# A change to a kernel

A Trainium2 kernel in raw Bass. Each change is traced through the code before it is run; then its result is given, and at the end why.

## The inputs

From the reference program:

~~~python
kernel_name = 'mk_adj_preln_d4_adj_r2_574c8e'
~~~

The reference program's inputs, by name, type and shape:

~~~text
x: float32 [4096, 128]
adj: float32 [4096, 4096]
L0_gnn_W: float32 [128, 128]
L0_gnn_a: float32 [64]
L1_gnn_W_self: float32 [128, 128]
L1_gnn_W_neigh: float32 [128, 128]
L2_gnn_W_msg: float32 [128, 128]
L2_gnn_b_msg: float32 [128]
L2_gnn_W_ih: float32 [384, 128]
L2_gnn_W_hh: float32 [384, 128]
L2_gnn_b_ih: float32 [384]
L2_gnn_b_hh: float32 [384]
L3_gnn_embed: float32 [128, 128]
L3_gnn_layer: float32 [256, 128]
L3_gnn_embed_bias: float32 [128]
L3_gnn_layer_bias: float32 [128]
~~~

## The kernel

This version passes the check below. Parts that the changes do not touch are left out, as marked.

~~~python
import concourse.bass as bass
from concourse import mybir
from contextlib import ExitStack
P = 128
N = 4096
D = 128
NT = N // P
TG = 4
NG = NT // TG
GW = TG * P
HEADS = 4
HD = D // HEADS
SPLIT = 1024.0
EPS_LN = 1e-5
EPS_BALL = 1e-7
MAX_TANH = 1.0 - 1e-6
SERIES_BELOW = 0.25
WIDE_SPREAD = 8.0
PIECE_T = NT // 2
PIECE = PIECE_T * P
NPIECE = 2 * NT
NBUF = 3
DVE_PART = PIECE // 2
ONE_FP8 = float(0x38)
PIECES_STATS, PIECES_PROJ, PIECES_SPLIT, PIECES_MAIN = 1, 1, 1, 5
HI = D + HEADS + 1
LO = D + HEADS
OPW = HI + LO
CHUNKS = N // GW
TURNS_START, TURNS_ROWS, TURNS_MASK, TURNS_LOGITS, TURNS_OUT, TURNS_OPERAND = 3, 11, 3, 3, 4, 7
TURNS_HEAD = 4 + TURNS_LOGITS * CHUNKS + 5 + TURNS_OUT * CHUNKS + 1
TURNS_TILE = TURNS_MASK * CHUNKS + HEADS * TURNS_HEAD
TURN_ROWS = TURNS_START
TURN_ATTEND = TURN_ROWS + TURNS_ROWS * NT
TURN_OPERAND = TURN_ATTEND + TURNS_TILE * NT
TURN_END = TURN_OPERAND + TURNS_OPERAND * NT
MASKED = 1e9
M_SELF, M_NEIGH, M_MSG, M_HR, M_HZ, M_HN, M_EMB, M_TOP, M_BOT = range(9)
NM = 9
M_IH = NM
N_RAW = (NM + 3) * D
R_EMB, R_LAY = 0, D
R_COL = 2 * D
N_ROWS = R_COL + 8
W_TOP = 4096.0
def build_graph_stack(nc, x_rows, adj_pieces, proj, consts0, matrices, vectors, p1_rows, out_rows):
    fp32, fp16, u8, u32 = mybir.dt.float32, mybir.dt.float16, mybir.dt.uint8, mybir.dt.uint32
    fp8 = mybir.dt.float8e4
    ALU = mybir.AluOpType
    ACT = mybir.ActivationFunctionType
    AX = mybir.AxisListType
    import math
    SCALE = 1.0 / math.sqrt(HD)
    with ExitStack() as ctx:
        def sb(name, shape, dt):
            return ctx.enter_context(nc.sbuf_tensor(name, shape, dt))
        def sem(name):
            return ctx.enter_context(nc.semaphore(name))
        adj = sb("adj", [P, NT, NT, P], u8)
        x = sb("x", [P, NT, D], fp32)
        hs_a = sb("hs_a", [P, NT, 2, D], fp16)
# ... lines 62 to 87 left out
        def take_words(n):
            at[0] += n
            return region_st[:, at[0] - n:at[0]]
# ... lines 91 to 95 left out
        def work():
            return take_words(GW)
        aT16, msgT, rT, zT, dT, row16, h3T16, z_rows = [work() for _ in range(8)]
# ... lines 99 to 103 left out
        h3T16 = h3T16.bitcast(fp16).rearrange("p (a n) -> p a n", a=2)
        row16 = row16.bitcast(fp16).rearrange("p (a t d) -> p a t d", a=2, t=TG)
        p1_sb = rowbuf[:, 0:GW]
# ... lines 107 to 109 left out
        b3e, b3l = vec[:, R_EMB:R_EMB + D], vec[:, R_LAY:R_LAY + D]
        b_msg = vec[:, R_COL:R_COL + 1]
        b_ih, b_hh = vec[:, R_COL + 1:R_COL + 4], vec[:, R_COL + 4:R_COL + 7]
        def col4(i):
            return scr[:, 4 * i:4 * i + 4]
        def tiles(v):
            return v.rearrange("p (t d) -> p t d", d=D)
        def tile(v, t):
            return v[:, t * D:(t + 1) * D]
        (NRM, CL, LNP, LNM, PP, SER, MASK, AT, KAP) = range(0, 18, 2)
        (NE_Z, NE_H, SSH, SSE, DOT, NE_E, N2, TH, ALF, XY, X2, TT, NUM, DEN, CA, CB, SSZ, SSA, BETA, SSC,
         COEF) = range(18, 39)
        Z_ONLY, H_ONLY, BOTH = (0, 1), (1, 2), (0, 2)
        def pair(i, part):
            return scr[:, 4 * (i + part[0]):4 * (i + part[1])]
        dve_junk = small[:, 80:208].bitcast(u8)
        STEPS_2, STEPS_3 = 59, 49
        y2e, y2l, brz, b_hn = scr[:, 158:159], scr[:, 159:160], scr[:, 160:162], scr[:, 162:163]
        top, w_scale, w_unscale = scr[:, 163:172], scr[:, 172:181], scr[:, 181:190]
        w_unsplit = scr[:, 190:199]
# ... lines 130 to 148 left out
        acc = ctx.enter_context(nc.psum_tensor("acc", [P, 8, GW], fp32))
        agg = acc[:, 0:2, :]
        bank = [acc[:, i, :] for i in range(8)]
        tr16 = bank[2].bitcast(fp16).rearrange("p (a n) -> p a n", a=2)
        S = {n: sem(n) for n in (
# ... lines 154 to 167 left out
        def tile_of(g, t):
            return bass.ds(g * TG + t, 1)
        def group_of(g):
            return bass.ds(g * TG, TG)
        class Steps:
            def __init__(self, eng, s):
                self.eng, self.s, self.base, self.g, self.per, self.k = eng, s, 0, 0, 0, 0
            def loop(self, g, per):
                self.g, self.per, self.k = g, per, 0
            def end(self, trips):
                assert self.k == self.per, (self.k, self.per)
                self.base += trips * self.per
                self.g, self.per, self.k = 0, 0, 0
            def step(self, ins):
                ins.then_inc(self.s, 1)
                self.k += 1
                if not self.per:
                    self.base, self.k = self.base + 1, 0
            def settle(self):
                self.eng.wait_ge(self.s, self.base + self.g * self.per + self.k)
            def link(self, ins):
                self.step(ins)
                self.settle()
        @block.sync
        def _(sp):
# ... lines 193 to 199 left out
            def relay_and_refill(r, n_of, b):
                nxt = (b + 1) % NBUF
                sp.wait_ge(landing[nxt], 16 * r + (32 if nxt == 0 else 16))
                sp.sem_inc(S["landed"], 1)
                sp.wait_ge(S["conv_v"], n_of + 1)
                sp.wait_ge(S["conv_s"], n_of + 1)
                sp.dma_start(stage[:, b, :], adj_pieces[bass.ds(n_of + NBUF, 1)].rearrange("a p n -> p (a n)")
                             if not isinstance(n_of, int) else adj_pieces[n_of + NBUF]).then_inc(landing[b], 16)
            rounds = (NPIECE - NBUF) // NBUF
            with sp.Fori(0, rounds) as r:
# ... lines 210 to 235 left out
            sp.sem_inc(S["p1_out"], 16)
            with sp.Fori(0, NG) as g:
                sp.wait_ge(S["p1_ready"], g + 1)
                sp.dma_start(p1_rows[:, group_of(g), :], tiles(p1_sb)).then_inc(S["p1_out"], 16)
            sp.wait_ge(S["p1_out"], 16 * NG + 16)
            sp.wait_ge(S["uT_full"], NG)
            def fetch_p1(g):
                buf = p1_in[:, bass.ds(g % 2 * GW, GW)] if not isinstance(g, int) else p1_in[:, g % 2 * GW:(g % 2 + 1) * GW]
                sp.dma_start(tiles(buf), p1_rows[:, group_of(g), :]).then_inc(S["p1_in"], 16)
            def store(g):
                sp.wait_ge(S["x4_ready"], g + 1)
                sp.dma_start(out_rows[:, group_of(g), :], x[:, group_of(g), :]).then_inc(S["out_done"], 16)
            fetch_p1(0)
            sp.wait_ge(S["p1_in"], 16)
# ... lines 250 to 258 left out
        def _(dve):
            v = nc.vector
            me = Steps(dve, S["dve_step"])
            def copy(dst, src):
                return v.tensor_scalar(dst, src, 1.0, None, ALU.mult)
            def convert(n):
                dve.wait_ge(S["landed"], n + 1)
                adj_flat = adj[:].rearrange("p i j n -> p (i j n)")
                src = region_st[:, bass.ds((n % NBUF) * PIECE, DVE_PART)]
                v.tensor_scalar(adj_flat[:, bass.ds(n * PIECE, DVE_PART)], src, ONE_FP8, None, ALU.mult).then_inc(S["conv_v"], 1)
            def anchor():
                v.memset(small[:, 50:51], 0.0)
            def statistics(g):
                anchor()
                for t in range(TG):
                    me.step(v.bn_stats(st[:, t, :], x[:, tile_of(g, t), :].rearrange("p a d -> p (a d)")))
                me.settle()
                anchor()
                for t in range(TG):
                    me.step(v.bn_aggr(mv[:, t, :], st[:, t, :]))
                me.settle()
                me.step(copy(mean[:, group_of(g)].rearrange("p (t a) -> p t a", a=1), mv[:, :, 0:1]))
                v.tensor_scalar(rs[:, group_of(g)].rearrange("p (t a) -> p t a", a=1), mv[:, :, 1:2], EPS_LN,
                                1.0 / SPLIT ** 2, ALU.add, ALU.mult).then_inc(S["ve_ready"], 1)
            def normalised(g, dst, steps=True):
                for t in range(TG):
                    last = v.tensor_scalar(dst(t), x[:, tile_of(g, t), :].rearrange("p a d -> p (a d)"),
                                           mean[:, tile_of(g, t)],
                                           rs[:, tile_of(g, t)], ALU.subtract, ALU.mult)
                    if steps and t < TG - 1:
                        me.step(last)
                return last
# ... lines 291 to 307 left out
            me.end(NG)
            dve.wait_ge(S["rs_ready"], NG)
            def early_rows(g):
                normalised(g, lambda t: xn_early[:, bass.ds(g % 2, 1), t, :].rearrange("p a d -> p (a d)")
                           if not isinstance(g, int) else xn_early[:, g % 2, t, :], steps=False).then_inc(S["xn0_ready"], 1)
            early_rows(0)
            with dve.Fori(1, NG) as g:
# ... lines 315 to 327 left out
            me.step(v.tensor_tensor(wide, wide, rden[:, 4:5], ALU.max))
            v.tensor_scalar(shift, extall[:, 0:4], -SCALE, math.log(SPLIT), ALU.mult, ALU.add).then_inc(S["shift_ready"], 1)
            n0 = NG * (PIECES_STATS + PIECES_PROJ)
            dve.wait_ge(S["w_ready"], HEADS)
            me.step(v.memset(op0[:, :, D + HEADS:HI], 1.0))
            dve.wait_ge(S["whi_ready"], 1)
            v.tensor_tensor(op0[:, :, HI + D:OPW], w[:], op0[:, :, D:D + HEADS], ALU.subtract).then_inc(S["wlo_ready"], 1)
            with dve.Fori(0, NG) as g:
                y = xp[:, group_of(g), :]
# ... lines 337 to 343 left out
                v.tensor_tensor(op0[:, group_of(g), HI:HI + D], y, op0[:, group_of(g), 0:D],
                                ALU.subtract).then_inc(S["op0_ready"], 1)
            n1 = n0 + NG * PIECES_SPLIT
            def attend(g, n):
# ... lines 348 to 367 left out
                operand(g, 0, xn, hs_a)
            def operand(g, count, xnew, hs):
                dve.wait_ge(S["rs_ready"], g + NG + count + 1)
                normalised(g, lambda t: xnew[:, t, :]).then_inc(S["xnew_ready"], 1)
                dve.wait_ge(S["hi_ready"], g + count + 1)
                dve.wait_ge(S["xnew_ready"], g + count + 1)
                v.scalar_tensor_tensor(hs[:, group_of(g), 1, :], xnew, 0.0, hs[:, group_of(g), 0, :],
                                       ALU.max, ALU.subtract).then_inc(S["hs_ready"], 1)
                dve.wait_ge(S["hs_ready"], g + count + 1)
            with dve.Fori(0, NG - 1) as g:
                me.loop(g, 4 + 2 * TG + 1 + TG - 1)
# ... lines 379 to 381 left out
            def general_attention():
                turn = S["turn"]
                def row_of(v3, i):
                    return v3[:, bass.ds(i, 1), :].rearrange("p a d -> p (a d)")
                def tile_statistics(i, at, scale):
                    dve.wait_ge(turn, at)
                    anchor()
                    v.bn_stats(gst, row_of(x, i)).then_inc(turn, 1)
                    dve.wait_ge(turn, at + 1)
                    anchor()
                    v.bn_aggr(gmv, gst).then_inc(turn, 1)
                    dve.wait_ge(turn, at + 2)
                    v.tensor_scalar(grs, gmv[:, 1:2], EPS_LN, scale, ALU.add, ALU.mult).then_inc(turn, 1)
                    dve.wait_ge(turn, at + 4)
                    v.tensor_scalar(gxn, row_of(x, i), gmv[:, 0:1], grs, ALU.subtract, ALU.mult).then_inc(turn, 1)
                dve.wait_ge(turn, 2)
                copy(wa, bank[0][:, 0:2 * HEADS]).then_inc(turn, 1)
# ... lines 399 to 453 left out
                with dve.Fori(0, NT) as i:
# ... lines 455 to 460 left out
                    dve.wait_ge(turn, at + 6)
                    v.scalar_tensor_tensor(lo, gxn, 0.0, hi, ALU.max, ALU.subtract).then_inc(turn, 1)
                dve.wait_ge(turn, TURN_END + 1)
            me.link(v.tensor_reduce(odd, deg[:], AX.X, ALU.min))
# ... lines 465 to 498 left out
            v.memset(small[:, 51:52], 0.0).then_inc(S["w16_ready"], 1)
            def low_aggregate(g, count):
                dve.wait_ge(S["aThi_ready"], g + count + 1)
                src = agg[:, bass.ds((g + count) % 2, 1), :].rearrange("p a n -> p (a n)")
                v.scalar_tensor_tensor(aT16[:, 1, :], src, 1.0 / SPLIT, aT16[:, 0, :], ALU.mult,
                                       ALU.subtract).then_inc(S["aT_ready"], 1)
            with dve.Fori(0, NG) as g:
                me.loop(g, TG + 1 + 2 * TG + 1 + (TG - 1))
# ... lines 507 to 518 left out
            C = col4
            def artanh_start(part):
                nrm, (clipped, floored) = pair(NE_Z, part), (pair(CL, part), pair(NRM, part))
                me.step(v.tensor_scalar(floored, nrm, EPS_BALL, None, ALU.max))
                v.tensor_scalar(clipped, nrm, EPS_BALL, MAX_TANH, ALU.max, ALU.min).then_inc(S["ln_in"], 1)
            def artanh_series(part, count):
                clipped, square, series = pair(CL, part), pair(PP, part), pair(SER, part)
                dve.wait_ge(S["ln_in"], count)
                me.link(v.tensor_tensor(square, clipped, clipped, ALU.mult))
                me.step(v.reciprocal(pair(KAP, part), pair(NRM, part)))
                me.link(v.tensor_scalar(series, square, 1.0 / 11, None, ALU.mult))
                for k in (9, 7, 5, 3):
                    me.link(v.scalar_tensor_tensor(series, series, 1.0 / k, square, ALU.add, ALU.mult))
                me.step(v.scalar_tensor_tensor(series, series, 1.0, clipped, ALU.add, ALU.mult))
                me.step(v.tensor_scalar(pair(MASK, part), clipped, SERIES_BELOW, None, ALU.is_lt))
            def artanh_finish(part, count):
                series, at = pair(SER, part), pair(AT, part)
                dve.wait_ge(S["ln_out"], count)
                me.link(v.tensor_tensor(at, pair(LNP, part), pair(LNM, part), ALU.subtract))
                me.link(v.scalar_tensor_tensor(series, at, -0.5, series, ALU.mult, ALU.add))
                me.link(v.tensor_tensor(series, series, pair(MASK, part), ALU.mult))
                me.link(v.scalar_tensor_tensor(at, at, 0.5, series, ALU.mult, ALU.add))
                me.link(v.tensor_tensor(pair(KAP, part), at, pair(KAP, part), ALU.mult))
            def dots(e_tiles, bias, scale):
                for t in range(TG):
                    me.step(v.tensor_tensor_reduce(out=tile(dve_junk, t), in0=e_tiles(t), in1=bias, scale=scale,
                                                   scalar=0.0, op0=ALU.mult, op1=ALU.add, accum_out=C(DOT)[:, t:t + 1]))
            def exp_argument(kappa):
                me.link(v.tensor_tensor(C(N2), C(NE_E), kappa, ALU.mult))
                v.tensor_scalar(C(N2), C(N2), EPS_BALL, None, ALU.max).then_inc(S["th_in"], 1)
            def sum_coefficients(kappa, th_count, y2):
                dve.wait_ge(S["th_in"], th_count)
                me.link(v.reciprocal(C(ALF), C(N2)))
                me.link(v.tensor_tensor(C(ALF), C(ALF), kappa, ALU.mult))
                dve.wait_ge(S["th_out"], th_count)
                me.link(v.tensor_tensor(C(ALF), C(ALF), C(TH), ALU.mult))
                me.step(v.tensor_tensor(C(XY), C(ALF), C(DOT), ALU.mult))
                me.link(v.tensor_tensor(C(X2), C(ALF), C(ALF), ALU.mult))
                me.step(v.tensor_scalar(C(TT), C(XY), 2.0, 1.0, ALU.mult, ALU.add))
                me.link(v.tensor_tensor(C(X2), C(X2), C(SSE), ALU.mult))
                me.step(v.scalar_tensor_tensor(C(NUM), C(TT), y2, C(ALF), ALU.add, ALU.mult))
                me.step(v.scalar_tensor_tensor(C(DEN), C(X2), y2, C(TT), ALU.mult, ALU.add))
                me.link(v.tensor_scalar(C(CB), C(X2), -1.0, 1.0, ALU.mult, ALU.add))
                me.link(v.tensor_scalar(C(DEN), C(DEN), EPS_BALL, None, ALU.max))
                me.link(v.reciprocal(C(DEN), C(DEN)))
                me.step(v.tensor_tensor(C(CA), C(NUM), C(DEN), ALU.mult))
                me.link(v.tensor_tensor(C(CB), C(CB), C(DEN), ALU.mult))
            def ball_rows(e_tiles, bias):
                for t in range(TG):
                    me.step(v.tensor_scalar(tile(z_rows, t), e_tiles(t), C(CA)[:, t:t + 1], None, ALU.mult))
                me.settle()
                for t in range(TG):
                    last = v.scalar_tensor_tensor(tile(z_rows, t), bias, C(CB)[:, t:t + 1], tile(z_rows, t), ALU.mult, ALU.add)
                    if t < TG - 1:
                        me.step(last)
                last.then_inc(S["z_ready"], 1)
            def layer2(a, b, c):
                A, B, E = a is not None, b is not None, c is not None
                if A:
                    low_aggregate(a, NG)
                if B:
                    dve.wait_ge(S["row16hi_ready"], b + 1)
                    v.scalar_tensor_tensor(row16[:, 1, :, :], tiles(dT), 0.0, row16[:, 0, :, :], ALU.max,
                                           ALU.subtract).then_inc(S["row16_ready"], 1)
                part = BOTH if B and E else H_ONLY if B else Z_ONLY
                if E:
                    dve.wait_ge(S["nrmz_ready"], c + 1)
                if B:
                    dve.wait_ge(S["nrmh_ready"], b + 1)
                if B or E:
                    count = b + 1 if B else NG + 1
                    artanh_start(part)
                if B:
                    me.step(copy(ssh[:, group_of(b)], C(SSH)))
                if B or E:
                    artanh_series(part, count)
                if A:
                    me.step(v.tensor_tensor(dT, hT16[:, 0, :], hT16[:, 1, :], ALU.add))
                if B or E:
                    artanh_finish(part, count)
                if E:
                    v.tensor_scalar(C(COEF), pair(KAP, Z_ONLY), SPLIT, None, ALU.mult).then_inc(S["coef_ready"], 1)
                if A:
                    dve.wait_ge(S["gates_full"], a + 1)
                    dve.wait_ge(S["rz_ready"], a + 1)
                    me.link(v.scalar_tensor_tensor(rT, bank[7], b_hn, rT, ALU.add, ALU.mult))
                    v.scalar_tensor_tensor(rT, rT, w_unsplit[:, M_HN:M_HN + 1], bank[6], ALU.mult,
                                           ALU.add).then_inc(S["t_ready"], 1)
                    dve.wait_ge(S["n_ready"], a + 1)
                    me.link(v.scalar_tensor_tensor(dT, dT, 1.0 / SPLIT, rT, ALU.mult, ALU.subtract))
                    me.link(v.tensor_tensor(zT, zT, dT, ALU.mult))
                    v.tensor_tensor(zT, zT, rT, ALU.add).then_inc(S["u_ready"], 1)
                if E:
                    dve.wait_ge(S["bhi_ready"], c + 1)
                    v.tensor_tensor(hs_a[:, group_of(c), 1, :], tiles(z_rows), hs_a[:, group_of(c), 0, :],
                                    ALU.subtract).then_inc(S["hs_ready"], 1)
                if B:
                    dve.wait_ge(S["sqe_ready"], b + 1)
                    dots(lambda t: tile(bank[3], t), b3e, w_unsplit[:, M_EMB:M_EMB + 1])
                    dve.wait_ge(S["nrme_ready"], b + 1)
                    exp_argument(pair(KAP, H_ONLY))
                if A:
                    dve.wait_ge(S["uT_full"], a + 1)
                    v.tensor_tensor(x[:, group_of(a), :], x[:, group_of(a), :], tiles(bank[7]), ALU.add).then_inc(S["x3_ready"], 1)
                    dve.wait_ge(S["x3_ready"], a + 1)
                    statistics(a)
                if B:
                    sum_coefficients(pair(KAP, H_ONLY), b + 1, y2e)
                    me.link(v.tensor_scalar(C(CA), C(CA), w_unsplit[:, M_EMB:M_EMB + 1], None, ALU.mult))
                if A:
                    dve.wait_ge(S["rs_ready"], a + 3 * NG + 1)
                    normalised(a, lambda t: tile(dT, t)).then_inc(S["xnew_ready"], 1)
                if E:
                    dve.wait_ge(S["hs_ready"], c + 2 * NG + 1)
                if B:
                    ball_rows(lambda t: tile(bank[3], t), b3e)
            layer2(0, None, None)
            layer2(1, 0, None)
            with dve.Fori(2, NG) as g:
                me.loop(g - 2, STEPS_2)
                layer2(g, g - 1, g - 2)
            me.end(NG - 2)
            layer2(None, NG - 1, NG - 2)
            layer2(None, None, NG - 1)
            with dve.Fori(0, NG) as g:
                me.loop(g, STEPS_3)
                low_aggregate(g, 2 * NG)
                dve.wait_ge(S["norms_full"], g + 1)
                copy(C(SSA), bank[5][:, 0:TG]).then_inc(S["ssa_ready"], 1)
                dve.wait_ge(S["nrmh_ready"], g + NG + 1)
                v.tensor_scalar(C(N2), C(NE_H), EPS_BALL, None, ALU.max).then_inc(S["th_in"], 1)
                dve.wait_ge(S["th_in"], g * 2 + NG + 1)
                me.link(v.reciprocal(C(BETA), C(N2)))
                dve.wait_ge(S["th_out"], g * 2 + NG + 1)
                me.link(v.tensor_tensor(C(BETA), C(BETA), C(TH), ALU.mult))
                me.step(v.tensor_scalar(C(COEF), C(BETA), w_unscale[:, M_BOT:M_BOT + 1], None, ALU.mult))
                me.link(v.tensor_tensor(C(SSC), C(BETA), C(BETA), ALU.mult))
                me.link(v.tensor_tensor(C(SSC), C(SSC), C(SSA), ALU.mult))
                v.tensor_tensor(C(SSC), C(SSC), ssh[:, group_of(g)], ALU.add).then_inc(S["ssc_ready"], 1)
                dve.wait_ge(S["p1_in"], g * 16 + 16)
                dve.wait_ge(S["p2_full"], g + 1)
                def vrow(t):
                    return tile(dT, t)
                for t in range(TG):
                    last = v.scalar_tensor_tensor(vrow(t), tile(bank[3], t), C(COEF)[:, t:t + 1],
# ... lines 664 to 677 left out
                dve.wait_ge(S["z_ready"], g + NG + 1)
                v.tensor_tensor(x[:, group_of(g), :], x[:, group_of(g), :], tiles(z_rows), ALU.add).then_inc(S["x4_ready"], 1)
                dve.wait_ge(S["x4_ready"], g + 1)
            me.end(NG)
        @block.gpsimd
        def _(pool):
            q = nc.gpsimd
            def power(dst, src, half):
                return q.tensor_tensor(dst, src, half, ALU.pow)
            pool.wait_ge(S["consts_set"], 1)
            def inverse_deviation(g, count):
                pool.wait_ge(S["ve_ready"], g + count + 1)
                power(rs[:, group_of(g)], rs[:, group_of(g)], mhalf).then_inc(S["rs_ready"], 1)
            with pool.Fori(0, NG) as g:
                inverse_deviation(g, 0)
# ... lines 693 to 708 left out
            def norm_h(g):
                pool.wait_ge(S["ssh_ready"], g + 1)
                power(col4(NE_H), col4(SSH), phalf).then_inc(S["nrmh_ready"], 1)
            def norm_e(g, count):
                pool.wait_ge(S["sqe_ready"], g + count + 1)
                power(col4(NE_E), col4(SSE), phalf).then_inc(S["nrme_ready"], 1)
            def norm_z(g):
                pool.wait_ge(S["sqz_ready"], g + 1)
                power(col4(NE_Z), col4(SSZ), phalf).then_inc(S["nrmz_ready"], 1)
            inverse_deviation(0, 3 * NG)
            with pool.Fori(1, NG) as g:
# ... lines 720 to 726 left out
            with pool.Fori(0, NG) as g:
                pool.wait_ge(S["ssa_ready"], g + 1)
                power(col4(NE_H), col4(SSA), phalf).then_inc(S["nrmh_ready"], 1)
                pool.wait_ge(S["ssc_ready"], g + 1)
                power(col4(NE_Z), col4(SSC), phalf).then_inc(S["nrmz_ready"], 1)
                norm_e(g, NG)
        @block.scalar
        def _(act):
            a = nc.scalar
            def convert(n):
                act.wait_ge(S["landed"], n + 1)
                adj_flat = adj[:].rearrange("p i j n -> p (i j n)")
                a.activation(adj_flat[:, bass.ds(n * PIECE + DVE_PART, PIECE - DVE_PART)],
                             region_st[:, bass.ds((n % NBUF) * PIECE + DVE_PART, PIECE - DVE_PART)], ACT.Copy,
                             scale=ONE_FP8).then_inc(S["conv_s"], 1)
            def relu_rows_T(g):
                act.wait_ge(S["tr0_full"], g + 1)
                dst = hT_early[:, bass.ds(g % 2, 1), :].rearrange("p a n -> p (a n)") if not isinstance(g, int) else hT_early[:, g % 2, :]
                a.activation(dst, bank[4], ACT.Relu, scale=1.0 / SPLIT).then_inc(S["hT0_ready"], 1)
            def projections(g):
                act.wait_ge(S["xp_full"], g + 1)
                for half in range(2):
                    b = bank[5 + half][:, 0:2 * (D + HEADS)].rearrange("p (t c) -> p t c", c=D + HEADS)
                    a.activation(xp[:, bass.ds(g * TG + 2 * half, 2), :], b[:, :, 0:D], ACT.Copy)
                    last = a.activation(w[:, bass.ds(g * TG + 2 * half, 2), :], b[:, :, D:D + HEADS], ACT.Copy)
                last.then_inc(S["xp_read"], 1)
# ... lines 753 to 762 left out
            for h in range(HEADS):
                wh = w[:, :, h:h + 1].rearrange("p t a -> p (t a)")
                a.activation(wh, wh, ACT.Exp, bias=shift[:, h:h + 1], scale=SCALE).then_inc(S["w_ready"], 1)
            act.wait_ge(S["w_ready"], HEADS)
            a.copy(op0[:, :, D:D + HEADS], w[:]).then_inc(S["whi_ready"], 1)
            n0 = NG * (PIECES_STATS + PIECES_PROJ)
            with act.Fori(0, NG) as g:
                act.wait_ge(S["y_ready"], g + 1)
                a.copy(op0[:, group_of(g), 0:D], xp[:, group_of(g), :]).then_inc(S["hi0_ready"], 1)
                convert(g + n0)
            def high_part(g, cnt, src, hs, func):
                act.wait_ge(S["xnew_ready"], g + cnt + 1)
                a.activation(hs[:, group_of(g), 0, :], src, func).then_inc(S["hi_ready"], 1)
            n1 = n0 + NG * PIECES_SPLIT
            with act.Fori(0, NG) as g:
# ... lines 778 to 780 left out
            def own_rows_T(g, cnt):
                act.wait_ge(S["pre_tr"], g + cnt + 1)
                a.activation(hT16, tr16, ACT.Copy).then_inc(S["pre_hT"], 1)
            def high_aggregate(g, cnt, square):
                act.wait_ge(S["agg_full"], g + cnt + 1)
                src = agg[:, bass.ds((g + cnt) % 2, 1), :].rearrange("p a n -> p (a n)")
                if square:
                    a.activation(msgT, src, ACT.Square, scale=1.0 / SPLIT)
                a.activation(aT16[:, 0, :], src, ACT.Copy, scale=1.0 / SPLIT).then_inc(S["aThi_ready"], 1)
            def square_sums(src, sums, scale=1.0):
                for t in range(TG):
                    last = a.activation(tile(junk8, t), src(t), ACT.Square, scale=scale, accum_out=sums[:, t:t + 1])
                return last
            def logarithms(part, n):
                act.wait_ge(S["ln_in"], n)
                a.activation(pair(LNP, part), pair(CL, part), ACT.Ln, bias=1.0)
                a.activation(pair(LNM, part), pair(CL, part), ACT.Ln, bias=1.0, scale=-1.0).then_inc(S["ln_out"], 1)
            def tanh_of(n):
                act.wait_ge(S["th_in"], n)
                a.activation(col4(TH), col4(N2), ACT.Tanh).then_inc(S["th_out"], 1)
            act.wait_ge(S["flag_ready"], 1)
            general = act.value_load(flag, min_val=0, max_val=1)
            with act.If(general > 0):
                with act.Fori(0, NT) as i:
                    for h in range(HEADS):
                        k = CHUNKS * TURNS_MASK + h * TURNS_HEAD + 4 + CHUNKS * TURNS_LOGITS + 2
                        act.wait_ge(S["turn"], i * TURNS_TILE + (TURN_ATTEND + k))
                        a.activation(logits, logits, ACT.Exp, bias=gmax, accum_out=gden).then_inc(S["turn"], 1)
                act.wait_ge(S["turn"], TURN_END + 1)
            with act.Fori(0, NG) as g:
                own_rows_T(g, 0)
                high_aggregate(g, 0, False)
                high_part(g, NG, tiles(dT), hs_b, ACT.Relu)
            def layer2(s, b, c):
                A, B, E = s is not None, b is not None, c is not None
                if A:
                    if not (isinstance(s, int) and s == 0):
                        act.wait_ge(S["u_ready"], s)
                    own_rows_T(s, NG)
                    high_aggregate(s, NG, False)
                if B:
                    act.wait_ge(S["xnew_ready"], b + 2 * NG + 1)
                    a.activation(row16[:, 0, :, :], tiles(dT), ACT.Relu).then_inc(S["row16hi_ready"], 1)
                if E:
                    act.wait_ge(S["z_ready"], c + 1)
                    square_sums(lambda t: tile(z_rows, t), col4(SSZ)).then_inc(S["sqz_ready"], 1)
                if B:
                    act.wait_ge(S["row16_ready"], b + 1)
                    a.activation(dT, dT, ACT.Relu).then_inc(S["relu_ready"], 1)
                    act.wait_ge(S["relu_ready"], b + 1)
                    square_sums(lambda t: tile(dT, t), col4(SSH), 1.0 / SPLIT).then_inc(S["ssh_ready"], 1)
                if A:
                    act.wait_ge(S["msg_full"], s + 1)
                    a.activation(msgT, bank[6], ACT.Relu, bias=b_msg, scale=w_unscale[:, M_MSG:M_MSG + 1]).then_inc(S["msg_ready"], 1)
                if B or E:
                    logarithms(BOTH if B and E else H_ONLY if B else Z_ONLY, b + 1 if B else NG + 1)
                if B:
                    act.wait_ge(S["h3_tr"], b + 1)
                    a.activation(h3T16, tr16, ACT.Copy).then_inc(S["h3T_ready"], 1)
                if E:
                    act.wait_ge(S["coef_ready"], c + 1)
                    act.wait_ge(S["sqz_ready"], c + 1)
                    for t in range(TG):
                        r = tile(z_rows, t)
                        last = a.activation(r, r, ACT.Copy, scale=col4(COEF)[:, t:t + 1])
                    last.then_inc(S["zs_ready"], 1)
                    act.wait_ge(S["zs_ready"], c + 1)
                    a.activation(hs_a[:, group_of(c), 0, :], tiles(z_rows), ACT.Copy).then_inc(S["bhi_ready"], 1)
                if A:
                    act.wait_ge(S["gates_full"], s + 1)
                    a.activation(rT, bank[4], ACT.Sigmoid, bias=brz[:, 0:1], scale=w_unsplit[:, M_HR:M_HR + 1])
                    a.activation(zT, bank[5], ACT.Sigmoid, bias=brz[:, 1:2], scale=w_unsplit[:, M_HZ:M_HZ + 1]).then_inc(S["rz_ready"], 1)
                if B:
                    act.wait_ge(S["emb_full"], b + 1)
                    square_sums(lambda t: tile(bank[3], t), col4(SSE), w_unsplit[:, M_EMB:M_EMB + 1]).then_inc(S["sqe_ready"], 1)
                if A:
                    act.wait_ge(S["t_ready"], s + 1)
                    a.activation(rT, rT, ACT.Tanh, bias=b_ih[:, 2:3]).then_inc(S["n_ready"], 1)
                if B:
                    act.wait_ge(S["top_full"], b + 1)
                    act.wait_ge(S["p1_out"], b * 16 + 16)
                    a.activation(p1_sb, bank[4], ACT.Copy, scale=w_unsplit[:, M_TOP:M_TOP + 1]).then_inc(S["p1_ready"], 1)
                    tanh_of(b + 1)
            act.wait_ge(S["w16_ready"], 1)
            layer2(0, None, None)
            layer2(1, 0, None)
            with act.Fori(2, NG) as g:
                layer2(g, g - 1, g - 2)
            layer2(None, NG - 1, NG - 2)
            layer2(None, None, NG - 1)
            with act.Fori(0, NG) as g:
                high_aggregate(g, 2 * NG, True)
                tanh_of(g * 2 + NG + 1)
                act.wait_ge(S["v_ready"], g + 1)
                square_sums(lambda t: tile(dT, t), col4(SSE)).then_inc(S["sqe_ready"], 1)
                logarithms(Z_ONLY, g + NG + 2)
                tanh_of(g * 2 + NG + 2)
        @block.tensor
        def _(pe):
            mm = nc.tensor.matmul
            adj8 = adj[:].bitcast(fp8)
            def transposes(src, dst):
                for t in range(TG):
                    last = nc.tensor.transpose(dst[:, t * D:(t + 1) * D], src(t), ident[:])
                return last
            def per_tile(srcT, weights, dst):
                for t in range(TG):
                    last = mm(dst[:, t * D:(t + 1) * D], srcT[:, t * D:(t + 1) * D], weights, start=True, stop=True)
                return last
            pe.wait_ge(S["proj_in"], 16)
# ... lines 891 to 893 left out
            for g in range(NG):
                pe.wait_ge(S["xn0_ready"], g + 1)
                transposes(lambda t: xn_early[:, g % 2, t, :], bank[4]).then_inc(S["tr0_full"], 1)
                pe.wait_ge(S["hT0_ready"], g + 1)
                if g:
# ... lines 899 to 917 left out
            def split_transposes(src):
                for part in range(2):
                    for t in range(TG):
                        last = nc.tensor.transpose(tr16[:, part, t * D:(t + 1) * D], src(part, t), ident16[:])
                return last
            def rows_times(srcT, m, dst):
                for t in range(TG):
                    for part, other in ((0, 0), (0, 1), (1, 0)):
                        last = mm(tile(dst, t), srcT[:, part, t * D:(t + 1) * D], w16[:, other, m, :],
                                  start=(part + other == 0), stop=(part == 1))
                return last
            def matrix_times(m, srcT, dst, stop=True):
                for other, part in ((0, 0), (0, 1), (1, 0)):
                    last = mm(dst, w16[:, other, m, :], srcT[:, part, :], start=(part + other == 0), stop=(stop and other == 1))
                return last
            def own_transposes(s):
                c = s % NG
                if s == 0:
                    pe.wait_ge(S["w16_ready"], 1)
                hs = hs_a if s < NG else hs_b
                split_transposes(lambda part, t: hs[:, c * TG + t, part, :]).then_inc(S["pre_tr"], 1)
            def own_self(s):
                pe.wait_ge(S["pre_hT"], s + 1)
                if s:
                    pe.wait_ge(S["xnew_ready"], s + NG)
                else:
                    pe.wait_ge(S["w16_ready"], 1)
                rows_times(hT16, M_SELF, bank[4]).then_inc(S["l1_self"], 1)
            def neighbours(s):
                pe.wait_ge(S["aT_ready"], s + 1)
                rows_times(aT16, M_NEIGH, bank[3]).then_inc(S["l1_neigh"], 1)
            def hidden_gates(s):
                pe.wait_ge(S["pre_hT"], s + 1)
                if s > NG:
                    pe.wait_ge(S["rz_ready"], s - NG)
                    pe.wait_ge(S["x3_ready"], s - NG)
                    if s > NG + 1:
                        pe.wait_ge(S["p1_ready"], s - NG - 1)
                else:
                    pe.wait_ge(S["hs_ready"], 2 * NG)
                matrix_times(M_HR, hT16, bank[4], stop=False)
                matrix_times(M_HZ, hT16, bank[5], stop=False)
                matrix_times(M_HN, hT16, bank[7])
            def message(s):
                pe.wait_ge(S["aT_ready"], s + 1)
                if s > NG:
                    pe.wait_ge(S["t_ready"], s - NG)
                matrix_times(M_MSG, aT16, bank[6]).then_inc(S["msg_full"], 1)
            def message_gates(s):
                pe.wait_ge(S["msg_ready"], s - NG + 1)
                mm(bank[4], tile(w_ih, 0), msgT, start=False, stop=True)
                mm(bank[5], tile(w_ih, 1), msgT, start=False, stop=True)
                mm(bank[6], tile(w_ih, 2), msgT, start=True, stop=True).then_inc(S["gates_full"], 1)
            def update_back(s):
                pe.wait_ge(S["u_ready"], s - NG + 1)
                for t in range(TG):
                    last = nc.tensor.transpose(tile(bank[7], t), tile(zT, t), ident[:])
                last.then_inc(S["uT_full"], 1)
            def new_transposes(s):
                pe.wait_ge(S["row16_ready"], s - NG + 1)
                split_transposes(lambda part, t: row16[:, part, t, :]).then_inc(S["h3_tr"], 1)
            def embed(s):
                pe.wait_ge(S["h3T_ready"], s - NG + 1)
                if s > NG:
                    pe.wait_ge(S["z_ready"], s - NG)
                rows_times(h3T16, M_EMB, bank[3]).then_inc(S["emb_full"], 1)
            def own_part(s):
                if s > NG:
                    pe.wait_ge(S["p1_ready"], s - NG)
                if s + 1 < 2 * NG:
                    pe.wait_ge(S["rz_ready"], s - NG + 2)
                rows_times(h3T16, M_TOP, bank[4]).then_inc(S["top_full"], 1)
            def norms(s):
                pe.wait_ge(S["aT_ready"], s + 1)
                for t in range(TG):
                    last = mm(bank[5][:, t:t + 1], tile(msgT, t), ones_col, start=True, stop=True)
                last.then_inc(S["norms_full"], 1)
            def bottom(s):
                if s == 2 * NG:
                    pe.wait_ge(S["z_ready"], NG)
                rows_times(aT16, M_BOT, bank[3]).then_inc(S["p2_full"], 1)
            own = {1: {44: own_transposes, 56: own_self}, 2: {62: own_transposes}, 3: {}}
            after = {1: {8: neighbours},
                     2: {1: hidden_gates, 8: message, 15: message_gates},
                     3: {6: norms, 9: bottom}}
            late = {11: new_transposes, 24: embed, 32: own_part}
            back = {54: update_back}
            final = {42: update_back, 45: new_transposes, 46: embed, 47: own_part}
            pe.wait_ge(S["acc_read"], NG)
            pe.wait_ge(S["odd_ready"], 1)
            mm(bank[0][0:1, 0:1], odd, ones_col, start=True, stop=True).then_inc(S["odd_sum"], 1)
            pe.wait_ge(S["flag_ready"], 1)
            general = pe.value_load(flag, min_val=0, max_val=1)
            with pe.If(general > 0):
                turn = S["turn"]
                pe.wait_ge(turn, 1)
                mm(bank[0][:, 0:2 * HEADS], gw[:, D:2 * D], gw[:, 2 * D:2 * D + 2 * HEADS], start=True, stop=True).then_inc(turn, 1)
                with pe.Fori(0, NT) as i:
                    at = i * TURNS_ROWS + TURN_ROWS
                    pe.wait_ge(turn, at + 6)
                    nc.tensor.transpose(bank[0][:, 0:D], gxn, ident[:]).then_inc(turn, 1)
                    pe.wait_ge(turn, at + 9)
                    mm(bank[1][:, 0:D], tile(pT, 0), gw[:, 0:D], start=True, stop=True).then_inc(turn, 1)
                with pe.Fori(0, NT) as i:
                    at = i * TURNS_TILE + TURN_ATTEND
                    for c in range(CHUNKS):
                        pe.wait_ge(turn, at + (c * TURNS_MASK + 1))
                        for t in range(TG):
                            last = mm(tile(bank[0], t), a16[:, t * P:(t + 1) * P], ident16[:], start=True, stop=True)
                        last.then_inc(turn, 1)
                    for h in range(HEADS):
                        k = CHUNKS * TURNS_MASK + h * TURNS_HEAD
                        pe.wait_ge(turn, at + (k + 2))
                        mm(bank[1][:, 0:1], tile(pT, 0), wa[:, HEADS + h:HEADS + h + 1],
                           start=True, stop=True).then_inc(turn, 1)
# ... lines 1033 to 1036 left out
                        for c in range(CHUNKS):
                            pe.wait_ge(turn, at + (k + c * TURNS_OUT))
                            transposes(lambda t: logits[:, (c * TG + t) * P:(c * TG + t + 1) * P], bank[3]).then_inc(turn, 1)
                            pe.wait_ge(turn, at + (k + c * TURNS_OUT + 2))
                            for t in range(TG):
# ... lines 1042 to 1045 left out
            for s in range(3 * NG):
# ... lines 1047 to 1051 left out
                for k in range(2 * NT):
# ... lines 1053 to 1063 left out
                    if c == 0 and jt % TG == 0 and part == 0:
                        pe.wait_ge(S["hs_ready"], (layer - 1) * NG + jt // TG + 1)
                    last = mm(dst, hs[:, jt, part, :], adj8[:, c * TG:(c + 1) * TG, jt, :],
                              start=(k == 0), stop=(k == 2 * NT - 1))
# ... lines 1068 to 1070 left out
def kernel(**inputs):
# ... lines 1072 to 1096 left out
    args = [nc.dram_tensor(k, a.shape, _mybir.dt.from_np(a.dtype), kind="ExternalInput").ap() for k, a in arrays.items()]
    p1 = nc.dram_tensor("p1_rows", (P, NT, D), _mybir.dt.float32, kind="Internal").ap()
    out = nc.dram_tensor("out_rows", (P, NT, D), _mybir.dt.float32, kind="ExternalOutput").ap()
# ... lines 1100 to 1103 left out
~~~

## The check

Each version is built for the chip and then run in the instruction-level simulator with its race detector on. The run must end, and the outputs must be finite and agree with the reference within bounds. A version can fail by a data race, a semaphore race, a deadlock, NaN or inf, wrong values, a read of memory that it has not written, or a refusal by the build. The simulator fills memory that was never written with NaN and refuses most reads of bytes that still belong to an earlier tile.

## Change 1, to the kernel above

~~~diff
--- before.py
+++ after.py
@@ -577,16 +577,21 @@
                 if A:
                     low_aggregate(a, NG)
                 if B:
+                    dve.wait_ge(S["rs_ready"], b + 3 * NG + 1)
+                    normalised(b, lambda t: tile(dT, t)).then_inc(S["xnew_ready"], 1)
+                if E:
+                    ball_rows(lambda t: tile(bank[3], t), b3e)
+                if B:
                     dve.wait_ge(S["row16hi_ready"], b + 1)
                     v.scalar_tensor_tensor(row16[:, 1, :, :], tiles(dT), 0.0, row16[:, 0, :, :], ALU.max,
                                            ALU.subtract).then_inc(S["row16_ready"], 1)
                 part = BOTH if B and E else H_ONLY if B else Z_ONLY
+                count = b + 1 if B else NG + 1
                 if E:
                     dve.wait_ge(S["nrmz_ready"], c + 1)
                 if B:
                     dve.wait_ge(S["nrmh_ready"], b + 1)
                 if B or E:
-                    count = b + 1 if B else NG + 1
                     artanh_start(part)
                 if B:
                     me.step(copy(ssh[:, group_of(b)], C(SSH)))
@@ -594,11 +599,6 @@
                     artanh_series(part, count)
                 if A:
                     me.step(v.tensor_tensor(dT, hT16[:, 0, :], hT16[:, 1, :], ALU.add))
-                if B or E:
-                    artanh_finish(part, count)
-                if E:
-                    v.tensor_scalar(C(COEF), pair(KAP, Z_ONLY), SPLIT, None, ALU.mult).then_inc(S["coef_ready"], 1)
-                if A:
                     dve.wait_ge(S["gates_full"], a + 1)
                     dve.wait_ge(S["rz_ready"], a + 1)
                     me.link(v.scalar_tensor_tensor(rT, bank[7], b_hn, rT, ALU.add, ALU.mult))
@@ -608,10 +608,10 @@
                     me.link(v.scalar_tensor_tensor(dT, dT, 1.0 / SPLIT, rT, ALU.mult, ALU.subtract))
                     me.link(v.tensor_tensor(zT, zT, dT, ALU.mult))
                     v.tensor_tensor(zT, zT, rT, ALU.add).then_inc(S["u_ready"], 1)
+                if B or E:
+                    artanh_finish(part, count)
                 if E:
-                    dve.wait_ge(S["bhi_ready"], c + 1)
-                    v.tensor_tensor(hs_a[:, group_of(c), 1, :], tiles(z_rows), hs_a[:, group_of(c), 0, :],
-                                    ALU.subtract).then_inc(S["hs_ready"], 1)
+                    v.tensor_scalar(C(COEF), pair(KAP, Z_ONLY), SPLIT, None, ALU.mult).then_inc(S["coef_ready"], 1)
                 if B:
                     dve.wait_ge(S["sqe_ready"], b + 1)
                     dots(lambda t: tile(bank[3], t), b3e, w_unsplit[:, M_EMB:M_EMB + 1])
@@ -622,16 +622,15 @@
                     v.tensor_tensor(x[:, group_of(a), :], x[:, group_of(a), :], tiles(bank[7]), ALU.add).then_inc(S["x3_ready"], 1)
                     dve.wait_ge(S["x3_ready"], a + 1)
                     statistics(a)
+                if E:
+                    dve.wait_ge(S["bhi_ready"], c + 1)
+                    v.tensor_tensor(hs_a[:, group_of(c), 1, :], tiles(z_rows), hs_a[:, group_of(c), 0, :],
+                                    ALU.subtract).then_inc(S["hs_ready"], 1)
                 if B:
                     sum_coefficients(pair(KAP, H_ONLY), b + 1, y2e)
                     me.link(v.tensor_scalar(C(CA), C(CA), w_unsplit[:, M_EMB:M_EMB + 1], None, ALU.mult))
-                if A:
-                    dve.wait_ge(S["rs_ready"], a + 3 * NG + 1)
-                    normalised(a, lambda t: tile(dT, t)).then_inc(S["xnew_ready"], 1)
                 if E:
                     dve.wait_ge(S["hs_ready"], c + 2 * NG + 1)
-                if B:
-                    ball_rows(lambda t: tile(bank[3], t), b3e)
             layer2(0, None, None)
             layer2(1, 0, None)
             with dve.Fori(2, NG) as g:
@@ -821,6 +820,9 @@
                 if B:
                     act.wait_ge(S["xnew_ready"], b + 2 * NG + 1)
                     a.activation(row16[:, 0, :, :], tiles(dT), ACT.Relu).then_inc(S["row16hi_ready"], 1)
+                if A:
+                    act.wait_ge(S["msg_full"], s + 1)
+                    a.activation(msgT, bank[6], ACT.Relu, bias=b_msg, scale=w_unscale[:, M_MSG:M_MSG + 1]).then_inc(S["msg_ready"], 1)
                 if E:
                     act.wait_ge(S["z_ready"], c + 1)
                     square_sums(lambda t: tile(z_rows, t), col4(SSZ)).then_inc(S["sqz_ready"], 1)
@@ -830,13 +832,24 @@
                     act.wait_ge(S["relu_ready"], b + 1)
                     square_sums(lambda t: tile(dT, t), col4(SSH), 1.0 / SPLIT).then_inc(S["ssh_ready"], 1)
                 if A:
-                    act.wait_ge(S["msg_full"], s + 1)
-                    a.activation(msgT, bank[6], ACT.Relu, bias=b_msg, scale=w_unscale[:, M_MSG:M_MSG + 1]).then_inc(S["msg_ready"], 1)
+                    act.wait_ge(S["gates_full"], s + 1)
+                    a.activation(rT, bank[4], ACT.Sigmoid, bias=brz[:, 0:1], scale=w_unsplit[:, M_HR:M_HR + 1])
+                    a.activation(zT, bank[5], ACT.Sigmoid, bias=brz[:, 1:2], scale=w_unsplit[:, M_HZ:M_HZ + 1]).then_inc(S["rz_ready"], 1)
+                if B:
+                    act.wait_ge(S["h3_tr"], b + 1)
+                    a.activation(h3T16, tr16, ACT.Copy).then_inc(S["h3T_ready"], 1)
+                if A:
+                    act.wait_ge(S["t_ready"], s + 1)
+                    a.activation(rT, rT, ACT.Tanh, bias=b_ih[:, 2:3]).then_inc(S["n_ready"], 1)
                 if B or E:
                     logarithms(BOTH if B and E else H_ONLY if B else Z_ONLY, b + 1 if B else NG + 1)
                 if B:
-                    act.wait_ge(S["h3_tr"], b + 1)
-                    a.activation(h3T16, tr16, ACT.Copy).then_inc(S["h3T_ready"], 1)
+                    act.wait_ge(S["emb_full"], b + 1)
+                    square_sums(lambda t: tile(bank[3], t), col4(SSE), w_unsplit[:, M_EMB:M_EMB + 1]).then_inc(S["sqe_ready"], 1)
+                    act.wait_ge(S["top_full"], b + 1)
+                    act.wait_ge(S["p1_out"], b * 16 + 16)
+                    a.activation(p1_sb, bank[4], ACT.Copy, scale=w_unsplit[:, M_TOP:M_TOP + 1]).then_inc(S["p1_ready"], 1)
+                    tanh_of(b + 1)
                 if E:
                     act.wait_ge(S["coef_ready"], c + 1)
                     act.wait_ge(S["sqz_ready"], c + 1)
@@ -846,21 +859,6 @@
                     last.then_inc(S["zs_ready"], 1)
                     act.wait_ge(S["zs_ready"], c + 1)
                     a.activation(hs_a[:, group_of(c), 0, :], tiles(z_rows), ACT.Copy).then_inc(S["bhi_ready"], 1)
-                if A:
-                    act.wait_ge(S["gates_full"], s + 1)
-                    a.activation(rT, bank[4], ACT.Sigmoid, bias=brz[:, 0:1], scale=w_unsplit[:, M_HR:M_HR + 1])
-                    a.activation(zT, bank[5], ACT.Sigmoid, bias=brz[:, 1:2], scale=w_unsplit[:, M_HZ:M_HZ + 1]).then_inc(S["rz_ready"], 1)
-                if B:
-                    act.wait_ge(S["emb_full"], b + 1)
-                    square_sums(lambda t: tile(bank[3], t), col4(SSE), w_unsplit[:, M_EMB:M_EMB + 1]).then_inc(S["sqe_ready"], 1)
-                if A:
-                    act.wait_ge(S["t_ready"], s + 1)
-                    a.activation(rT, rT, ACT.Tanh, bias=b_ih[:, 2:3]).then_inc(S["n_ready"], 1)
-                if B:
-                    act.wait_ge(S["top_full"], b + 1)
-                    act.wait_ge(S["p1_out"], b * 16 + 16)
-                    a.activation(p1_sb, bank[4], ACT.Copy, scale=w_unsplit[:, M_TOP:M_TOP + 1]).then_inc(S["p1_ready"], 1)
-                    tanh_of(b + 1)
             act.wait_ge(S["w16_ready"], 1)
             layer2(0, None, None)
             layer2(1, 0, None)
@@ -998,11 +996,11 @@
                 rows_times(aT16, M_BOT, bank[3]).then_inc(S["p2_full"], 1)
             own = {1: {44: own_transposes, 56: own_self}, 2: {62: own_transposes}, 3: {}}
             after = {1: {8: neighbours},
-                     2: {1: hidden_gates, 8: message, 15: message_gates},
+                     2: {1: hidden_gates, 6: message, 11: message_gates},
                      3: {6: norms, 9: bottom}}
-            late = {11: new_transposes, 24: embed, 32: own_part}
-            back = {54: update_back}
-            final = {42: update_back, 45: new_transposes, 46: embed, 47: own_part}
+            late = {15: new_transposes, 26: embed, 32: own_part}
+            back = {44: update_back}
+            final = {36: update_back, 45: new_transposes, 46: embed, 47: own_part}
             pe.wait_ge(S["acc_read"], NG)
             pe.wait_ge(S["odd_ready"], 1)
             mm(bank[0][0:1, 0:1], odd, ones_col, start=True, stop=True).then_inc(S["odd_sum"], 1)
~~~

### Trace

1. Diff in order.
   - DVE `layer2`: `normalised(...)` into `dT` (`rs_ready`, `xnew_ready`) moves from A's end to B's start, index b.
   - `ball_rows` (bank 3, `CA`, `CB`, `z_rows`, `z_ready`) moves from B's end to E's start.
   - `count` is hoisted.
   - `artanh_finish` and `COEF` move behind the GRU arithmetic.
   - The `hs_a` low part (`bhi_ready`, `hs_ready`) moves behind `statistics(a)`.
   - ACT: `msgT`, the sigmoids and the tanh move earlier; `p1_sb` and `tanh_of` move before the `z_rows` scaling and `bhi_ready`.
   - PE: slots become message 6, message_gates 11, new_transposes 15, embed 26, update_back 44, final update_back 36.

2. Counting: NG = 8. Does `STEPS_2 = 59` still hold? In the loop A, B and E are all present, so moving 3 steps of `normalised` and 7 of `ball_rows` between branches leaves the sum at the passing version's 59. Outside the loop `per` is 0 and each step advances `base`. The `count` value for layer2(0, None, None) is unused there.

3. `normalised(b)`. At g=2 it handles b=1 and waits `rs_ready >= 26`. Pool gives that from `ve_ready`, signalled by `statistics(1)` one trip earlier, which is when a was 1. The first use is layer2(1,0,None) with 25; the last is layer2(None,7,6) with 32, from `statistics(7)`. ACT waits `xnew_ready` at b+17, and increments still come in order. PE's only wait on it, in `own_self`, stays in layer 1.

4. `dT` lifetime. Could the new write hit a live reader? The last trip's reads of `dT` are the GRU links, settled. ACT's Relu and square sums of the earlier `dT` finished before `nrmh_ready`. In the new trip ACT reads `dT`, DVE waits `row16hi_ready`, ACT relus in place after `row16_ready`, `ssh_ready` feeds pool, and DVE waits `nrmh_ready` before `me.step(v.tensor_tensor(dT, hT16...` overwrites it. That closes it. Its own read-after-write, `dT` used in the third GRU op, follows `me.link(... rT ...)`, which settles all earlier steps. The skill's warning that the per-op DRAIN does not make DVE read-after-write safe is thereby met.

5. `ball_rows` for c. At g=2 it uses `CA`, `CB` of layer2(1,0,None), where b was 0 = c. Their last writes are `me.link`s, so settled. No `CA` write intervenes. Bank 3 still holds embed(0): the next embed, for index 1, has `pe.wait_ge(S["z_ready"], s - NG)` = 1, met by this `ball_rows`. `square_sums` of bank 3 for the next index waits `emb_full`, so ACT and DVE do not share the bank there; `dots` waits `sqe_ready`. Does the one-trip delay starve embed? `ball_rows(0)` stands before anything in trip 2 that needs embed(1); no cycle.

6. `z_rows`. Writing c+1 requires the readers of c to be done: ACT's scaled copy and high part precede `bhi_ready`, and DVE's subtraction precedes its wait `hs_ready >= c + 2*NG + 1`. Both occur in the trip before. ACT's `SSZ` and square sums wait `z_ready`; the in-place scale waits `coef_ready` and `sqz_ready`. Closed.

7. Scratch. `LNP`, `LNM` and `CL`: DVE waits `ln_out` in the same trip before the next `artanh_start`. `SER` and `MASK`, left as unsettled steps, are covered by the next link whether A is present or not. `COEF` of the next trip follows `bhi_ready`. `SSE` is rewritten only after `emb_full(b+1)`, which follows `z_ready(b)`, hence after `sum_coefficients(b-1)`. Pool's branch order is partly unseen, but the arrivals remain z squares, then h squares, then e squares, then `ve_ready`, as before.

8. ACT against DVE in one trip, say s=4, b=3, c=2.
   - ACT: u_ready 4, aggregate, row16 high, msg, z squares, h squares, sigmoids, h3T, tanh, logs, e squares, p1, `tanh_of`, scaling, bhi.
   - DVE: aggregate low, normalised, `ball_rows`, row16 low, `ln_in`, GRU to `u_ready`, `ln_out`, `coef`, `sqe`, `th_in`, uT/x3/statistics, bhi, `th_out`.
   - The tanh needs `t_ready`, which DVE gives after `ln_in` and `rz_ready`; logs need `ln_in`, already given; `tanh_of` needs `th_in`, which needs `sqe_ready`, earlier on ACT. `bhi` follows `tanh_of`, and DVE waits for it only after `th_in`. No cycle.

9. PE against them. message(6) needs `aT_ready`; message_gates(11) needs `msg_ready`, which follows only row16 high. new_transposes(15) needs `row16_ready`; embed(26) needs `h3T_ready`, behind `gates_full` from 11 and `h3_tr` from 15. own_part(32) needs `rz_ready`, given. update_back(44) needs `u_ready`, with no later PE dependency. Bank 2 is safe: own_transposes at 62 comes after embed, which waited `h3T_ready`; new_transposes comes after hidden_gates, which waited `pre_hT`. Bank 4: own_part waits the sigmoids, hidden_gates waits `p1_ready`. Bank 6: message waits `t_ready`. Bank 7: hidden_gates waits `x3_ready`. `msgT`, `zT` and `h3T16` have their PE readers ahead of a later signalled PE instruction; the skill gives matmuls in-order completion.

10. End of layer 2. The dispatch of `late` and `final` is left out; the indices fit running `final` in s=16. With the natural reading that jt = k//2, the aggregate waits `hs_ready >= 22` (c=5) at k=40. That signal now comes after `uT_full 8`, so a final update_back at 42 would hang; it is now 36. It also needs `top_full 7` from own_part at 32. Both precede 40. c=6 is needed at k=48: layer2(None,7,6) needs new_transposes, embed and own_part at 45, 46, 47, with embed's `z_ready 7` given by `ball_rows(6)` at its start. c=7 at k=56 needs no further PE work. `bottom` needs `z_ready 8`, given in the last call.

11. Remaining places. `rT` and `hT16` rewrites by ACT stand behind `u_ready`, `row16` high behind the preceding trip's `h3_tr`. No operand is new, and no allocation changes.

12. No fault was found. The riskiest move is `hs_ready` behind `uT_full` at the layer boundary; `final = {36: update_back, ...}` closes it before k=40. The next is `ball_rows` a trip later, closed by embed's `z_ready` wait. The unseen dispatch leaves a small residue. The forecast is a pass.

Verdict before the run: it passes the check (chance of passing: 88 in 100).

### Result

The version passed the check.

## Why change 1 passed

A near version deadlocked:

~~~text
DeadlockException: Deadlock detected!
simulate(): machine quiescent with 53 timeline(s) still parked — deadlock:
  core 0 I-3307: parked on SemWait { wait: SyncWait { sync_type: semaphore, id: 132, ant_name: Some("xnew_ready"), wait_mode: sem_ge_imm, wait_value: Some(24), wait_reg: None }, receive_overhead_ns: 8 }
  core 0 I-8227: parked on SemWait { wait: SyncWait { sync_type: semaphore, id: 134, ant_name: Some("hs_ready"), wait_mode: sem_ge_imm, wait_value: Some(22), wait_reg: None }, receive_overhead_ns: 29 }
[cut]
~~~

From that version to this one:

~~~diff
--- before.py
+++ after.py
@@ -1001,5 +1001,5 @@
             late = {15: new_transposes, 26: embed, 32: own_part}
             back = {44: update_back}
-            final = {42: update_back, 45: new_transposes, 46: embed, 47: own_part}
+            final = {36: update_back, 45: new_transposes, 46: embed, 47: own_part}
             pe.wait_ge(S["acc_read"], NG)
             pe.wait_ge(S["odd_ready"], 1)
~~~

The weak point is the layer boundary. The change moves DVE's `hs_ready` increment for group c behind `dve.wait_ge(S["uT_full"], a + 1)`.

In the trip with a = 7, b = 6, c = 5, `hs_ready` 22 therefore needs `uT_full` 8, which the last `update_back` gives. PE issues that between the matmuls of layer 3's first aggregate, and the same aggregate waits `(layer - 1) * NG + jt // TG + 1` = 16 + 5 + 1 = 22 at jt = 20, which is k = 40 with two parts per jt.

`final = {36: update_back, ...}` puts the producer before that wait. The near version differs only in having 42 there. PE stops at k = 40, DVE waits for `uT_full` 8, and ACT, already in `layer2(None, NG - 1, NG - 2)`, waits `b + 2 * NG + 1` = 24. The message prints exactly `hs_ready` 22 and `xnew_ready` 24; DVE's own parked wait is likely among the lines cut.

Before the change 42 was safe, because the `hs_ready` subtraction stood ahead of the `uT_full` wait. The rule comes from the code: an in-order PE stream must issue the producer before its own wait that depends on it. The next groups fit too: 45 to 47 precede k = 48 for c = 6, and c = 7 at k = 56 needs no more PE work.

On a chip. No chip run of this version is shown, and a pass in the simulator leaves that open.

The trace in hindsight. The forecast was right. Step 10 decided it: it derived `hs_ready` 22 at k = 40, said that "a final update_back at 42 would hang", and closed it with 36. The near version's run confirms that sentence and the wait value 22; the index k = 40 is not printed. Step 10 guessed at the left-out dispatch of `final` and at jt = k // 2; the printed wait value 22 supports that reading. Step 7 rested on a partly unseen Pool branch order, and the passing run settles that doubt for the simulator. Recounts agree: 3 and 7 moved steps, `rs_ready` 25, 26 and 32, and `z_ready` 7 for the last embed.

To carry over. When a signal is moved behind a new wait on one engine, find the engine that consumes the signal and check, at the last trip of a layer, that it issues the new wait's producer before its own wait on the signal. Slot tables such as `final` must be recounted against the loop index of that wait.
